# A change to a kernel

A Trainium2 kernel in raw Bass. Each change is traced through the code before it is run; then its result is given, and at the end why.

## The inputs

The reference program's inputs, by name, type and shape:

~~~text
x: float32 [8, 256, 256]
ctx_2048: float32 [8, 256, 512]
itok_Bx1_68_817: int32 [8, 1]
mask_BxS2_fk1: float32 [8, 256]
mask_BxS2_ik0: int32 [8, 256]
mask_BxS2_if0: int32 [8, 256]
L0_attn_wq_w: float32 [256, 256]
L0_attn_wk_w: float32 [256, 256]
L0_attn_wv_w: float32 [256, 256]
L0_attn_q_norm_w: float32 [256]
L0_attn_k_norm_w: float32 [256]
L0_attn_alpha_w: float32 [1, 16384]
L0_attn_theta_w: float32 [1, 16384]
L0_attn_eta_w: float32 [1, 16384]
L0_attn_mem_w0: float32 [512, 256]
L0_attn_mem_w1: float32 [256, 512]
L0_attn_mem_ln_w: float32 [256]
L0_xattn_W_src: float32 [512, 512]
L0_xattn_b_src: float32 [512]
L0_xattn_W_tgt: float32 [256, 256]
L0_xattn_b_tgt: float32 [256]
L0_xattn_W_out: float32 [256, 512]
L0_xattn_b_out: float32 [256]
L0_ffn_Wg: float32 [8, 256, 256]
L0_ffn_Wu: float32 [8, 256, 256]
L0_ffn_Wd: float32 [8, 256, 256]
L0_ffn_Wr: float32 [256, 8]
L0_ffn_temperature: float32 [1]
L1_attn_W_toP: float32 [256, 128]
L1_attn_W_U: float32 [256, 128, 4]
L1_attn_W_F: float32 [256, 128]
L1_attn_W_V: float32 [128, 4]
L1_attn_W_lam: float32 [128, 64]
L1_attn_B_mat: float32 [128, 64]
L1_attn_C_mat: float32 [64, 128]
L1_attn_W_fromP: float32 [128, 256]
L1_xattn_b: float32 [256]
L1_ffn_router_w: float32 [32, 256]
L1_ffn_router_bias: float32 [32]
L1_ffn_gate_w: float32 [32, 128, 256]
L1_ffn_up_w: float32 [32, 128, 256]
L1_ffn_down_w: float32 [32, 256, 128]
L1_ffn_sgate_w: float32 [512, 256]
L1_ffn_sup_w: float32 [512, 256]
L1_ffn_sdown_w: float32 [256, 512]
L2_attn_Wq: float32 [256, 256]
L2_attn_Wk: float32 [256, 256]
L2_attn_Wv: float32 [256, 256]
L2_attn_Wo: float32 [256, 256]
L2_attn_ln_w: float32 [256]
L2_attn_ln_b: float32 [256]
L2_xattn_b: float32 [1]
L2_ffn_w_gate: int32 [768, 256]
L2_ffn_w_up: int32 [768, 256]
L2_ffn_w_down: int32 [256, 768]
L3_attn_Wq: float32 [256, 256]
L3_attn_bq: float32 [256]
L3_attn_Wk: float32 [256, 256]
L3_attn_bk: float32 [256]
L3_attn_Wv: float32 [256, 256]
L3_attn_bv: float32 [256]
L3_attn_Wo: float32 [256, 256]
L3_attn_bo: float32 [256]
L3_attn_Wq_lsr: float32 [16, 16, 32]
L3_attn_Wk_lsr: float32 [16, 16, 32]
L3_xattn_W_in: float32 [256, 256]
L3_xattn_b_in: float32 [256]
L3_xattn_g_res: float32 [256]
L3_xattn_g_init: float32 [512]
L3_ffn_w1: float32 [256, 1024]
L3_ffn_b1: float32 [1024]
L3_ffn_w2: float32 [1024, 256]
L3_ffn_b2: float32 [256]
~~~

## The kernel

This version passes the check below. Parts that the changes do not touch are left out, as marked.

~~~python
import math
from contextlib import ExitStack
from itertools import chain
import numpy as np
import concourse.bass as bass
from concourse import mybir
F32 = mybir.dt.float32
I32 = mybir.dt.int32
ALU = mybir.AluOpType
ACT = mybir.ActivationFunctionType
AX = mybir.AxisListType
P = 128
B, S, D = 8, 256, 256
N = B * S
NT = N // P
NG = 4
GT = N // NG
NEG = -1.0e30
PHASES = tuple(range(12))
MISC = [("ident", 128), ("ones", 128), ("half0", 128), ("half1", 128), ("tri", 128), ("iota", 256),
        ("pcol", 2), ("m16", 8), ("m32", 4), ("evo", 512), ("causal", 256), ("mhalf", 16)]
WCOLS = {
    0: [("wq", 512), ("wk", 512), ("wv", 512), ("gw", 768), ("qn", 256), ("kn", 256)],
    1: [("wsrc", 2048), ("wtgt", 512), ("wout", 1024), ("bk", 2), ("bt", 2), ("bv", 256), ("bo", 256)],
    2: [("wr", 16), ("temp", 1)],
    3: [("wp", 256), ("wu", 1024), ("wf", 256), ("wv", 4), ("wlam", 64), ("bm", 64), ("cm", 128), ("wfrom", 256)],
    4: [("b", 256)],
# ... lines 28 to 31 left out
    9: [("wq", 512), ("wk", 512), ("wv", 512), ("wo", 512), ("bq", 2), ("bk", 2), ("bv", 256), ("bo", 256),
        ("lq", 256), ("lk", 256)],
    10: [("win", 512), ("bin", 256), ("gres", 256), ("ginit", 256), ("lt", 512)],
    11: [("w1", 2048), ("w2", 2048), ("b1", 8), ("b2", 256)],
}
STATE = [("w0T", 1024), ("w1", 1024), ("w1T", 1024), ("ln", 256)]
def total(cols):
    return sum(c for _, c in cols)
class Engine:
    def __init__(self, sem):
        self.sem, self.n, self.items, self.seen = sem, 0, [], {}
    def wait(self, *after):
        for t in after:
            if t is None:
                continue
            if isinstance(t, list):
                self.wait(*t)
                continue
            sem, v = t
            if self.seen.get(sem.name, 0) < v:
                self.seen[sem.name] = v
                self.items.append((None, sem, v))
    def __call__(self, fn, *after, inc=True):
        self.wait(*after)
        if inc:
            self.n += 1
        self.items.append((fn, self.sem if inc else None, 1))
        return (self.sem, self.n) if inc else None
    def now(self):
        return (self.sem, self.n) if self.n else None
    def play(self, eng):
        for fn, sem, v in self.items:
            if fn is None:
                eng.wait_ge(sem, v)
            else:
                ins = fn(eng)
                if sem is not None:
                    ins.then_inc(sem, v)
class Flow:
    def __init__(self, sem):
        self.sem, self.n = sem, 0
class Slot:
    def __init__(self, ap):
        self.ap, self.free, self.done = ap, None, None
class Ring:
    def __init__(self, aps):
        self.slots, self.i = [a if isinstance(a, Slot) else Slot(a) for a in aps], 0
    def take(self):
        s = self.slots[self.i % len(self.slots)]
        self.i += 1
        return s
def program(nc, a, out):
    with ExitStack() as ctx:
        def sb(name, cols):
            return ctx.enter_context(nc.sbuf_tensor(name, [P, cols], F32))
        def sem(name):
            return ctx.enter_context(nc.semaphore(name))
        V, A, G, T, SP = (Engine(sem(n)) for n in ("s_dve", "s_act", "s_pool", "s_pe", "s_sp"))
        banks = [Slot(ctx.enter_context(nc.psum_tensor(f"ps{i}", [P, 512], F32))[:, :]) for i in range(8)]
        X = sb("X", NT * D)[:, :].rearrange("p (t d) -> p t d", d=D)
        XN = sb("XN", NT * D)[:, :].rearrange("p (t d) -> p t d", d=D)
        XT = sb("XT", 2 * N)[:, :].rearrange("p (k n) -> p k n", k=2)
        RING = sb("RING", 16 * 768)
        WA = [sb("WA0", 4608), sb("WA1", 4608)]
        CST = sb("CST", total(MISC))
        SML = sb("SML", 1024)
        SCRN = 14848
        SCR = sb("SCR", SCRN)
        def carve(t, cols):
            o, d = 0, {}
            for n, c in cols:
                d[n] = t[:, o:o + c]
                o += c
            return d
        C = carve(CST, MISC)
        ident, ones = C["ident"], C["ones"]
        def scratch(start=0):
            at = [start]
            def get(cols):
                at[0] += cols
                assert at[0] <= SCRN, at[0]
                return SCR[:, at[0] - cols:at[0]]
            return get
# ... lines 115 to 117 left out
        f_d = [Flow(sem(f"f_d{i}")) for i in range(4)]
        f_o = Flow(sem("f_o"))
        def dma(flow, dst, src, *after):
            flow.n += 16
            SP.wait(*after)
            SP.items.append((lambda e: e.dma_start(dst, src), flow.sem, 16))
            return (flow.sem, flow.n)
        def mm(ps, lhsT, rhs, start, stop, *after, inc=False):
            return T(lambda e: e.matmul(ps, lhsT, rhs, start=start, stop=stop), *after, inc=inc)
        def group(ps, pairs, *after, inc=True):
            for i, (l, r) in enumerate(pairs):
                t = mm(ps, l, r, i == 0, i == len(pairs) - 1, *(after if i == 0 else ()),
                       inc=inc and i == len(pairs) - 1)
            return t
        def tr(ps, src, *after, inc=False):
            return T(lambda e: e.transpose(ps, src, ident), *after, inc=inc)
        def tt(q, o, i0, i1, op, *after):
            return q(lambda e: e.tensor_tensor(o, i0, i1, op), *after)
        def ts(q, o, i0, s1, s2, op0, op1, *after):
            if op1 is None:
                return q(lambda e: e.tensor_scalar(o, i0, s1, None, op0), *after)
            return q(lambda e: e.tensor_scalar(o, i0, s1, s2, op0, op1), *after)
        def stt(o, i0, s, i1, op0, op1, *after):
            return V(lambda e: e.scalar_tensor_tensor(o, i0, s, i1, op0, op1), *after)
        def ttr(o, i0, i1, scale, init, op0, op1, acc, *after):
            return V(lambda e: e.tensor_tensor_reduce(out=o, in0=i0, in1=i1, scale=scale, scalar=init, op0=op0,
                                                      op1=op1, accum_out=acc), *after)
        def act(o, i, f, *after, bias=0.0, scale=1.0, acc=None):
            if acc is None:
                return A(lambda e: e.activation(o, i, f, bias=bias, scale=scale), *after)
            return A(lambda e: e.activation(o, i, f, bias=bias, scale=scale, accum_out=acc), *after)
        def cp(q, o, i, *after):
            if q is A:
                return A(lambda e: e.activation(o, i, ACT.Copy), *after)
            return q(lambda e: e.tensor_copy(o, i), *after)
        def red(o, i, op, *after, absolute=False):
            if absolute:
                return V(lambda e: e.tensor_reduce(o, i, AX.X, op, apply_absolute_value=True), *after)
            return V(lambda e: e.tensor_reduce(o, i, AX.X, op), *after)
        def inv_root(o, i, scale, eps, *after):
            n = o.shape[1]
            t = ts(G, o, i, scale, eps, ALU.mult, ALU.add, *after)
            return tt(G, o, o, C["mhalf"][:, 0:n], ALU.pow, t)
        def bc(ap, n):
            return ap.unsqueeze(2).to_broadcast([P, ap.shape[1], n])
        def rows(ap, n):
            return ap.unsqueeze(1).to_broadcast([P, n, ap.shape[1]])
        copies = [0]
        def evac(o, i, *after):
            copies[0] += 1
            return cp(A if copies[0] % 2 else V, o, i, *after)
        def barrier():
            t = [q.now() for q in (V, A, G, T)]
            for q in (V, A, G, T, SP):
                q.wait(t)
            return t
        W = {}
        w_tok = {}
        def load_weights(p, *after):
            if p > 11 or p not in PHASES:
                return
            W[p] = carve(WA[p % 2], WCOLS[p])
            n = total(WCOLS[p])
            if n:
                dst = WA[p % 2][:, 0:n]
                w_tok[p] = dma(f_w[p], dst.bitcast(I32) if p == 8 else dst, a[f"w{p}"], *after)
            else:
                w_tok[p] = None
# ... lines 186 to 189 left out
        sml = SML[:, 160:1024]
        def stats(src, t, eps, *after):
            for i in range(t, t + 4):
                u = V(lambda e, i=i: e.bn_stats(st6[:, i, :], src[:, i, :]), *after)
                u = V(lambda e, i=i: e.bn_aggr(mv[:, i, :], st6[:, i, :]), u)
            return inv_root(rstd[:, t:t + 4], mv[:, t:t + 4, 1], 1.0, eps, u)
        class Norm:
            def __init__(self, turn):
                self.tx, self.tn, self.turn, self.age, self.rs = [None] * NG, [None] * NT, turn, {}, {}
            def ready(self, g, *after):
                self.age[g] = 0
                self.rs[g] = stats(X, 4 * g, 1e-5, V.now(), *after)
            def scale(self, g):
                if self.tn[4 * g] is None:
                    for i in range(4 * g, 4 * g + 4):
                        self.tn[i] = ts(V, XN[:, i, :], X[:, i, :], mv[:, i, 0:1], rstd[:, i:i + 1], ALU.subtract,
                                        ALU.mult, self.rs[g])
            def flip(self, g):
                if self.turn and self.tx[g] is None:
                    self.tx[g] = turn_tiles(XN, g, ring_now[0], self.tn[4 * g + 3])
            def tick(self):
                for g in self.age:
                    self.age[g] += 1
                    if self.age[g] == 1:
                        self.scale(g)
                    if self.age[g] == 3:
                        self.flip(g)
            def __getitem__(self, g):
                self.scale(g)
                self.flip(g)
                return self.tx[g]
        class Store:
            def ready(self, g, *after):
                dma(f_o, out[:, 4 * g:4 * g + 4, :], X[:, 4 * g:4 * g + 4, :], *after)
            def scale(self, g):
                pass
            tick = lambda self: None
        ring_now, now, nxt = [None], [None], [None]
        def begin(ring):
            ring_now[0] = ring
            return now[0], now[0].tn
        def tick():
            now[0].tick()
            nxt[0].tick()
        def final(g, *after):
            if g == NG - 1:
                if isinstance(nxt[0], Norm):
                    for i in range(NG - 1):
                        nxt[0][i]
                barrier_tok[0] = barrier()
            nxt[0].ready(g, *after)
            if g == NG - 1:
                nxt[0].scale(g)
        barrier_tok = [None]
        def turn_tiles(src, g, ring, *after):
            done = []
            for k in range(2):
                b = ring.take()
                for i in range(4):
                    t = tr(b.ap[:, i * P:(i + 1) * P], src[:, 4 * g + i, k * P:(k + 1) * P], b.free, *after, inc=i == 3)
                b.free = evac(XT[:, k, g * GT:(g + 1) * GT], b.ap, t)
                done.append(b.free)
            return done
        def tok(t):
            return slice(t * P, (t + 1) * P)
        def psum(*which):
            return Ring([banks[i] for i in which])
        def l0_attn(w, tw):
            R = psum(*range(8))
# ... lines 259 to 274 left out
            XC = WA[1][:, 0:4096].rearrange("p (k n) -> p k n", k=2)
# ... lines 276 to 287 left out
            def gate_sums(t):
                for k in range(3):
                    j = junk_v.take()
                    j.free = tp[0] = ttr(j.ap[:, 0:256], XN[:, t, :], gw[:, k, :], 1.0, 0.0, ALU.mult, ALU.add,
                                         pp[:, k, t:t + 1], tn[t], tw, j.free)
            def gated(b, dst, t, *after):
                s = sgr.take()
                n = dst.shape[-1]
                u = act(s.ap[:, 0:n], b.ap[:, 0:n], ACT.Sigmoid, t, s.free)
                s.free = b.free = u = tt(V, dst, s.ap[:, 0:n], b.ap[:, 0:n], ALU.mult, u, *after)
                return u
# ... lines 299 to 330 left out
            QT = kT
# ... lines 332 to 357 left out
            R, RG, RF = psum(6, 7), psum(0, 1, 2, 3, 4), psum(5)
# ... lines 359 to 365 left out
            def lay(n):
                for _ in range(n):
                    next(fill)
# ... lines 369 to 393 left out
            SG = sgh[:, 0:2048].rearrange("p (j n) -> p j n", j=4)
            H = sgh[:, 2048:4096].rearrange("p (j n) -> p j n", j=4)
            HT = XN[:, 0:8, :].rearrange("p t d -> p (t d)").rearrange("p (m n) -> p m n", m=4)
            XF = XN[:, 8:16, :].rearrange("p t d -> p (t d)")
            YN, DY = (XF[:, o:o + 1024].rearrange("p (j n) -> p j n", j=4) for o in (0, 1024))
            DD = get(1024).rearrange("p (j n) -> p j n", j=4)
            DN = get(1024).rearrange("p (j n) -> p j n", j=4)
            DYT = get(1024).rearrange("p (k n) -> p k n", k=2)
# ... lines 402 to 542 left out
            R, RQ = psum(0, 1, 2, 3, 4), psum(6, 7)
# ... lines 544 to 557 left out
            def hidden(g):
                ht = HTs.take()
                tH = []
                for m in range(4):
                    b = R.take()
                    t = group(b.ap, [(w0T[:, k, tok(m)], QT[:, k, g * GT:(g + 1) * GT]) for k in range(2)],
                              b.free, tqT[g], t_w0)
                    tH.append(gated(b, ht.ap[:, m, :], t, ht.free))
                held[g] = (ht, tH)
# ... lines 567 to 605 left out
        def attend(get, nh, dk, dh, prep, q_of, k_of, v_of, mask_of, qscale, scale, post, causal=False):
            RS, RT, RO = psum(0, 1), psum(2, 3), psum(4, 5)
            QM = Ring([get(256) for _ in range(4)])
            SM = Ring([get(512).rearrange("p (q k) -> p q k", q=2) for _ in range(4)])
            PB = Ring([get(512).rearrange("p (q k) -> p q k", q=2) for _ in range(4)])
            PT = Ring([get(512).rearrange("p (k q) -> p k q", k=2) for _ in range(3)])
            MX = Ring([sml[:, 4 * i:4 * i + 4] for i in range(6)])
            RW = Ring([sml[:, 32 + 32 * i:32 + 32 * i + 2 * nh] for i in range(2)])
            RC = Ring([sml[:, 96 + 32 * i:96 + 32 * i + 2 * nh] for i in range(2)])
# ... lines 615 to 621 left out
            def finish(g):
                for _ in g:
                    pass
            def mask_q(b, h):
                if h == 0:
                    finish(preps[b])
                src, tq = q_of(b, h)
                d = QM.take()
                qm[(b, h)] = (d, ts(G, d.ap, src, hm[:, h % per:h % per + 1], qscale, ALU.mult, ALU.mult, d.free, tq))
# ... lines 631 to 717 left out
        def group_end():
            while ended:
                b, u = ended.pop(0)
                if b % 2:
                    final(b // 2, u)
        def unturn(o, rc, nh, OTs, OB, R, fr, t, v):
            dh = 256 // nh
            o.free = u = evac(OTs.rearrange("p k s -> p (k s)"), o.ap, t, fr.get("ots"))
            yield
            r = R.take()
            for q in range(2):
                for k in range(2):
                    t = tr(r.ap[:, q * 256 + k * P:q * 256 + (k + 1) * P], OTs[:, k, tok(q)], r.free, u, inc=k + q == 2)
            fr["ots"] = t
            r.free = rc.free = fr["scaled"] = tt(
                V, OB.rearrange("p q (h d) -> p q h d", d=dh), r.ap.rearrange("p (q h d) -> p q h d", q=2, d=dh),
                rc.ap.rearrange("p (h q) -> p q h", q=2).unsqueeze(3).to_broadcast([P, 2, nh, dh]), ALU.mult, t, v, fr.get("ob"))
        def project(OB, OT, R, fr):
            r = R.take()
            for k in range(2):
                for q in range(2):
                    t = tr(r.ap[:, k * 256 + q * P:k * 256 + (q + 1) * P], OB[:, q, tok(k)], r.free, fr["scaled"],
                           inc=k + q == 2)
            fr["ob"] = t
            r.free = fr["turned"] = evac(OT.rearrange("p k s -> p (k s)"), r.ap, t, fr.get("ot"))
        def by_two(get, n, cols, inner):
            return Ring([get(cols).rearrange("p (k s) -> p k s", k=inner) for _ in range(n)])
        def l0_xattn(w, tw):
            R = psum(6, 7)
# ... lines 747 to 756 left out
            CT = by_two(get, 2, 1024, 4)
            KB, QB, VB = (by_two(get, 2, 512, 2) for _ in range(3))
            OB, OT, OTs = (get(512).rearrange("p (k s) -> p k s", k=2) for _ in range(3))
            ld, cur, fr = {}, {}, {}
            def load(b):
                c = CT.take()
                ld[b] = (c, dma(f_d[1 + b % 2], c.ap, a["ctxT"][:, b, :, :], c.free))
# ... lines 764 to 799 left out
            def q_of(b, h):
                return cur[b][1].ap[:, h // 4, :], cur[b][4]
            def k_of(b, h):
                return cur[b][0].ap[:, h // 4, :], cur[b][3]
            def v_of(b, h):
                return [cur[b][2].ap[:, k, 32 * h:32 * h + 32] for k in range(2)], cur[b][5]
# ... lines 806 to 826 left out
        def ctx_attention(w, tw, nh):
            R = psum(6, 7)
# ... lines 829 to 847 left out
            KB, VB = (by_two(get, 2, 512, 2) for _ in range(2))
            if nh == 16:
                VM = Ring([get(1024).rearrange("p (e k s) -> p e k s", e=2, k=2) for _ in range(2)])
            OB, OTs = (get(512).rearrange("p (k s) -> p k s", k=2) for _ in range(2))
            ld, cur, fr = {}, {}, {}
            def load(b):
                k, v = KB.take(), VB.take()
                dma(f_d[1 + b % 2], k.ap, a["ctxT"][:, b, 0:2, :], k.free)
                ld[b] = (k, v, dma(f_d[1 + b % 2], v.ap, a["ctx"][:, 2 * b:2 * b + 2, 256:512], v.free))
# ... lines 857 to 860 left out
            def prep(b):
                k, v, tl = ld[b]
                if nh == 16:
                    m = VM.take()
                    for e in range(2):
                        tv = tt(G, m.ap[:, e, :, :], v.ap, rows(evo[:, e, :], 2), ALU.mult, tl, m.free)
                        yield
                    v.free = tv
                    cur[b] = (k, m, tl, tv)
                else:
                    cur[b] = (k, v, tl, tl)
                yield
            def q_of(b, h):
                return XT[:, h * dh // P, b * 256:(b + 1) * 256], tx[b // 2]
            def k_of(b, h):
                return cur[b][0].ap[:, h * dh // P, :], cur[b][2]
            def v_of(b, h):
                c = 32 * (h * dh // 32)
                v = cur[b][1].ap
                return [(v[:, h % 2, k, c:c + 32] if nh == 16 else v[:, k, c:c + 32]) for k in range(2)], cur[b][3]
            def post(b, o, rc, t, v):
                for s in cur[b][0:2]:
                    s.free = t
                if b + 2 < B:
                    load(b + 2)
                yield
                yield from unturn(o, rc, nh, OTs, OB, R, fr, t, v)
                xx = X[:, 2 * b:2 * b + 2, :]
                fr["ob"] = tt(G, xx, xx, OB, ALU.add, fr["scaled"], tn[2 * b + 1])
                ended.append((b, fr["ob"]))
                if nh == 8 and 8 in PHASES and 2 <= b:
                    dequantise(b - 2, 6)
            attend(get, nh, dh, dh, prep, q_of, k_of, v_of, lambda b, q: (am3[:, b, :], t_am), float(dh ** -0.5), 1.0,
                   post)
        def units(items, weight, tx, get, nh, t0=None, relu=None, lag=1, hb=2, bg=None, last=False, start=None):
            RG, RU, RD = psum(0, 1), psum(2, 3), psum(4, 5, 6, 7)
            ring_now[0] = RD
            HB = Ring([get(512 * nh).rearrange("p (m n) -> p m n", m=nh) for _ in range(hb)])
            SB = Ring([get(512) for _ in range(2)])
# ... lines 900 to 957 left out
        def ring_expert(name, n, per, *after):
            s0 = (n * per) % 16
            flow = f_r[s0]
            return dma(flow, RING[:, s0 * 768:(s0 + per) * 768], a[name][:, n, :], *after)
        l0e = {}
        def load_l0_experts(which, *after):
            if 2 in PHASES:
                for n in which:
                    l0e[n] = ring_expert("l0e", n, 2, *after)
        l1e = {}
        def load_l1_experts(*after):
            if 5 in PHASES:
                for n in range(16):
                    l1e[n] = ring_expert("l1e", n, 1, *after)
        def top_mask(vals, n, k, mask, *after):
            m8 = sml[:, 600:728].rearrange("p (t e) -> p t e", e=8)
            for t in range(NT):
                u = V(lambda e, t=t: e.max(m8[:, t, :], vals[:, t, 0:n]), *after)
                if t % 8 == 7:
                    yield
            u = V(lambda e: e.memset(m8[:, :, k:8], -1.0), u)
            for t in range(NT):
                u2 = V(lambda e, t=t: e.match_replace(mask[:, t, :], m8[:, t, :], vals[:, t, :], -2.0), u)
                if t % 8 == 7:
                    yield
            return ts(V, mask, mask, -2.0, None, ALU.is_equal, None, u2)
        def l0_ffn(w, tw):
            R = psum(4, 5, 6, 7)
# ... lines 986 to 1044 left out
        def l1_attn(w, tw):
            R = psum(*range(8))
# ... lines 1047 to 1052 left out
            FG = Ring([get(512) for _ in range(2)])
            TT = Ring([get(512) for _ in range(2)])
# ... lines 1055 to 1093 left out
        def l1_ffn(w, tw):
            R = psum(4, 5, 6, 7)
# ... lines 1096 to 1139 left out
                def done(t, n=n):
                    if n < 16:
                        l1e[n + 16] = ring_expert("l1e", n + 16, 1, t)
                        items[n + 16][3].append(l1e[n + 16])
# ... lines 1144 to 1172 left out
        def quantise_weights(work):
            for n in ("wq", "wk", "wv", "wo"):
                w4 = W[6][n].rearrange("p (b n) -> p b n", n=128)
                w6[n] = yield from quantise(w4, w4, 4, E4, work, w_tok[6])
                yield
        def l2_attn(w, tw):
            R = RG = psum(*range(8))
# ... lines 1180 to 1216 left out
            def batch(b_, i):
# ... lines 1218 to 1220 left out
                QK = parts["qk"].rearrange("p (q c n) -> p q c n", q=2, c=2)
                QR = wk[0].ap[:, 1024:2048].rearrange("p (q c n) -> p q c n", q=2, c=2)
                QKT = parts["qkt"].rearrange("p (c k s) -> p c k s", c=2, k=2)
                VB, PB, PT, OB, OT = (parts[n].rearrange("p (k s) -> p k s", k=2) for n in ("v", "p", "pt", "o", "ot"))
# ... lines 1225 to 1264 left out
                for q in range(2):
                    u2 = act(PB[:, q, :], s3[:, q, :], ACT.Exp, u, st.free, bias=m[:, 2 + q:3 + q], scale=1.0 / 16,
                             acc=rw[:, q:q + 1])
                b.free = u2
                yield
                ur = V(lambda e, rw=rw: e.reciprocal(rw[:, 2:4], rw[:, 0:2]), u2)
                b = R.take()
                for k in range(2):
                    for q in range(2):
                        t = tr(b.ap[:, k * 256 + q * P:k * 256 + (q + 1) * P], PB[:, q, tok(k)], b.free, u2,
                               inc=k + q == 2)
                b.free = u = cp(A, parts["pt"], b.ap, t, st.free)
                yield
                b = R.take()
# ... lines 1279 to 1290 left out
                for k in range(2):
                    for q in range(2):
                        t = tr(b.ap[:, k * 256 + q * P:k * 256 + (q + 1) * P], OB[:, q, tok(k)], b.free, u,
                               inc=k + q == 2)
                b.free = u = cp(A, parts["ot"], b.ap, t, st.free)
                yield
                b = R.take()
# ... lines 1298 to 1300 left out
                st.free = t
                xx = X[:, 2 * b_:2 * b_ + 2, :].rearrange("p t d -> p (t d)")
                b.free = u = tt(V, xx, xx, b.ap, ALU.add, t)
                if b_ % 2:
                    final(b_ // 2, u)
            groups = [[group_of(g) for g in (i, i + 2)] for i in range(2)]
            running, b_ = [], 0
            while b_ < B or running:
                for chain in groups:
                    if chain and next(chain[0], "end") == "end":
                        chain.pop(0)
                for g in running[:]:
                    if next(g, "end") == "end":
                        running.remove(g)
                tick()
                if b_ < B and len(running) < 4 and b_ // 2 in tx:
                    running.append(batch(b_, b_ % 4))
                    b_ += 1
        l2w = {}
        def dequantise(n, parts):
            c = 4608 // parts
            l2w[0] = ts(G, RING[:, n * c:(n + 1) * c], W[8]["wi"].bitcast(I32)[:, n * c:(n + 1) * c],
                        float(np.float32(1.0 / 127.0)), None, ALU.mult, None, w_tok[8])
        def l2_ffn(w, tw):
            R = psum(*range(8))
            get = scratch()
            tx, tn = begin(R)
            if not l2w:
                dequantise(0, 1)
            wf = RING[:, 0:4608]
            wg = wf[:, 0:1536].rearrange("p (k n) -> p k n", k=2)
            wu = wf[:, 1536:3072].rearrange("p (k n) -> p k n", k=2)
            wd = wf[:, 3072:4608].rearrange("p (m n) -> p m n", m=6)
            units([(lambda k, m: wg[:, k, tok(m)], lambda k, m: wu[:, k, tok(m)], lambda m: wd[:, m, :], l2w[0], None,
                    None)], None, tx, get, 6, t0=tn[-1], last=True)
        def l3_attn(w, tw):
            R = psum(6, 7)
            get = scratch()
            tx, tn = begin(R)
            w3 = {n: w[n].rearrange("p (k n) -> p k n", k=2) for n in ("wq", "wk", "wv", "wo")}
            lsr = {"wq": w["lq"].rearrange("p (k n) -> p k n", k=2), "wk": w["lk"].rearrange("p (k n) -> p k n", k=2)}
            F = by_two(get, 2, 512, 2)
            QB, KB = (Ring([RING[:, o + 1024 * i:o + 1024 * (i + 1)].rearrange("p (m s) -> p m s", m=4) for i in range(2)])
                      for o in (8192, 10240))
            VM = Ring([get(1024).rearrange("p (e k s) -> p e k s", e=2, k=2) for _ in range(2)])
            VB = by_two(get, 1, 512, 2)
            OB, OT, OTs = (get(512).rearrange("p (k s) -> p k s", k=2) for _ in range(3))
            evo = C["evo"].rearrange("p (e s) -> p e s", e=2)
            cur, fr = {}, {}
            def prep(b):
                tx[b // 2]
                sl = slice(b * 256, (b + 1) * 256)
                slots, tqk = [], []
                for n, bias, ring in (("wq", "bq", QB), ("wk", "bk", KB)):
                    f, dst = F.take(), ring.take()
                    r = R.take()
                    for m in range(2):
                        t = group(r.ap[:, m * 256:(m + 1) * 256], [(w3[n][:, k, tok(m)], XT[:, k, sl]) for k in range(2)],
                                  r.free, tx[b // 2], tw)
                    for m in range(2):
# ... lines 1361 to 1381 left out
                for m in range(2):
                    t = group(r.ap[:, m * 256:(m + 1) * 256],
                              [(XT[:, i, tok(2 * b + m)], w3["wv"][:, i, :]) for i in range(2)], r.free)
                r.free = u = tt(V, v.ap, r.ap.rearrange("p (k s) -> p k s", k=2), rows(w["bv"], 2), ALU.add, t, v.free)
                for e in range(2):
                    v.free = u2 = tt(G, vm.ap[:, e, :, :], v.ap, rows(evo[:, e, :], 2), ALU.mult, u, vm.free)
                cur[b] = (slots[1], slots[0], vm, tqk[0], tqk[1], u2)
            def q_of(b, h):
                return cur[b][1].ap[:, h // 4, :], cur[b][3]
            def k_of(b, h):
                return cur[b][0].ap[:, h // 4, :], cur[b][4]
            def v_of(b, h):
                c = 32 * (h // 2)
                return [cur[b][2].ap[:, h % 2, k, c:c + 32] for k in range(2)], cur[b][5]
            def post(b, o, rc, t, v):
# ... lines 1397 to 1403 left out
                xx = X[:, 2 * b:2 * b + 2, :]
                ub = tt(G, xx, xx, rows(w["bo"], 2), ALU.add, tn[2 * b + 1], tw)
                r = R.take()
                for q in range(2):
                    t = group(r.ap[:, q * 256:(q + 1) * 256], [(OT[:, k, tok(q)], w3["wo"][:, k, :]) for k in range(2)],
                              r.free, fr["turned"])
                fr["ot"] = t
                xx = xx.rearrange("p t d -> p (t d)")
                r.free = u = tt(V, xx, xx, r.ap, ALU.add, t, ub)
                ended.append((b, u))
            cm = C["causal"]
            attend(get, 16, 32, 16, prep, q_of, k_of, v_of, lambda b, q: (cm[:, 128:256] if q == 0 else cm, None), 1.0,
                   1.0 / math.sqrt(32.0), post, causal=True)
        def l3_xattn(w, tw):
            R = psum(*range(8))
            get = scratch()
            CX = get(8192).rearrange("p (t f) -> p t f", f=512)
            t_c = dma(f_d[1], CX, a["ctx"], tw)
            li = get(16).bitcast(I32)
            t_l = dma(f_d[0], li, a["if0_col"])
            _, tn = begin(R)
            junk = Ring([get(512) for _ in range(2)])
            ss1, r1, ss2, r2 = (sml[:, o:o + 16] for o in (0, 16, 32, 48))
            tx = []
            for g in range(NG):
                for i in range(4 * g, 4 * g + 4):
                    q = junk.take()
                    q.free = u = act(q.ap[:, 0:256], XN[:, i, :], ACT.Square, tn[i], q.free, acc=ss1[:, i:i + 1])
                u = inv_root(r1[:, 4 * g:4 * g + 4], ss1[:, 4 * g:4 * g + 4], 1.0 / 256, 1e-5, u)
                for i in range(4 * g, 4 * g + 4):
                    u2 = stt(XN[:, i, :], XN[:, i, :], r1[:, i:i + 1], w["gres"], ALU.mult, ALU.mult, u, tw)
                tx.append(turn_tiles(XN, g, R, u2))
            logp = np.float32(-0.001)
            dt = np.float32(-np.log(-np.expm1(logp)))
            c1, c2 = float(np.float32(1.0) / dt), float(dt * np.exp(logp))
            for i in range(NT):
                q = junk.take()
                q.free = u = act(q.ap, CX[:, i, :], ACT.Square, t_c, q.free, acc=ss2[:, i:i + 1])
            u = inv_root(r2, ss2, 1.0 / 512, 1e-5, u)
            for i in range(NT):
                v = stt(CX[:, i, 0:256], CX[:, i, 0:256], r2[:, i:i + 1], w["ginit"], ALU.mult, ALU.mult, u)
            t_u = ts(V, CX[:, :, 0:256], CX[:, :, 0:256], c1, c2, ALU.mult, ALU.mult, v)
            lf, be = sml[:, 64:80], sml[:, 80:112].rearrange("p (b h s) -> p b h s", h=2, s=2)
            lfv = lf.rearrange("p (b h) -> p b h", h=2)
            u = cp(V, lf, li, t_l)
            b = R.take()
            pc = b.ap[:, 0:16].rearrange("p (b h) -> p b h", h=2)
            mm(pc[:, :, 0], C["tri"], lfv[:, :, 0], True, True, u, b.free)
            mm(pc[:, :, 1], C["tri"], lfv[:, :, 1], True, False)
            t = mm(pc[:, :, 1], ones, lfv[:, :, 0], False, True, inc=True)
            u = ts(V, be[:, :, :, 0], pc, -1.0, None, ALU.add, None, t)
            u = ts(V, be[:, :, :, 1], pc, 255.0, None, ALU.add, None, t)
            b.free = u
            SEL = get(512).rearrange("p (h n) -> p h n", h=2)
            OH = get(512).rearrange("p (h n) -> p h n", h=2)
            PL = get(256)
            CN = get(256)
            DP = get(512).rearrange("p (h d) -> p h d", h=2)
            lt = w["lt"].rearrange("p (h s) -> p h s", h=2)
            win = w["win"].rearrange("p (k n) -> p k n", k=2)
            iota = C["iota"]
            prev = None
            for b_ in range(B):
                for h in range(2):
                    v = ts(V, OH[:, h, :], iota, be[:, b_, h, 0:1], None, ALU.is_equal, None, u, prev)
                    v = stt(OH[:, h, :], iota, be[:, b_, h, 1:2], OH[:, h, :], ALU.is_equal, ALU.add, v)
                b = R.take()
                t = group(b.ap[:, 0:256], [(ones, OH[:, h, :]) for h in range(2)], b.free, v)
                b.free = v = ts(V, CN, b.ap[:, 0:256], 1.0, None, ALU.min, None, t)
                v = V(lambda e: e.tensor_tensor_scan(PL, onesrow, CN, -1.0, ALU.mult, ALU.add), v, t_onesrow)
                v = ts(V, PL, PL, 0.0, 255.0, ALU.max, ALU.min, v)
                for h in range(2):
                    v2 = ts(V, SEL[:, h, :], PL, C["pcol"][:, h:h + 1], None, ALU.is_equal, None, v, prev)
                b = R.take()
                for h in range(2):
                    t = group(b.ap[:, h * 256:(h + 1) * 256],
                              [(lt[:, i, tok(h)], CX[:, 2 * b_ + i, 0:256]) for i in range(2)], b.free, t_u, tw)
                b.free = v3 = cp(A, DP.rearrange("p h d -> p (h d)"), b.ap, t, prev)
                b = R.take()
                for h in range(2):
                    t = group(b.ap[:, h * 256:(h + 1) * 256],
                              [(SEL[:, i, tok(h)], DP[:, i, :]) for i in range(2)]
                              + [(XT[:, k, tok(2 * b_ + h)], win[:, k, :]) for k in range(2)], b.free, v2, v3, tx)
                ub = tt(G, X[:, 2 * b_:2 * b_ + 2, :], X[:, 2 * b_:2 * b_ + 2, :], rows(w["bin"], 2), ALU.add, tn[-1], tw)
                xx = X[:, 2 * b_:2 * b_ + 2, :].rearrange("p t d -> p (t d)")
                b.free = v = tt(V, xx, xx, b.ap, ALU.add, t, ub)
                prev = [T.now()]
                tick()
                if b_ % 2:
                    final(b_ // 2, v)
        def l3_ffn(w, tw):
            R = psum(*range(8))
            get = scratch()
            tx, tn = begin(R)
            w1 = w["w1"].rearrange("p (k n) -> p k n", k=2)
            w2 = w["w2"].rearrange("p (m n) -> p m n", m=8)
            for g in range(NG):
                ub = tt(G, X[:, 4 * g:4 * g + 4, :], X[:, 4 * g:4 * g + 4, :], rows(w["b2"], 4), ALU.add, tn[-1], tw)
            units([(lambda k, m: w1[:, k, tok(m)], None, lambda m: w2[:, m, :], tw, None, None)], None, tx, get, 8, t0=ub,
                  relu=w["b1"], last=True)
        t_x = [dma(f_x[g], X[:, 4 * g:4 * g + 4, :], a["x"][:, 4 * g:4 * g + 4, :]) for g in range(NG)]
        t_c = dma(f_c, CST[:, :], a["cst"])
        for q in (V, A, G, T):
            q.wait(t_c)
        nhalf, onesrow = sml[:, 863:864], SML[:, 1024 - 2 - 256:1024 - 2]
        t_half = V(lambda e: e.memset(nhalf, 0.5))
        t_onesrow = V(lambda e: e.memset(onesrow, 1.0))
        layers = [l0_attn, l0_xattn, l0_ffn, l1_attn, ctx_attention, l1_ffn, l2_attn, ctx_attention, l2_ffn, l3_attn,
                  l3_xattn, l3_ffn]
        load_weights(PHASES[0])
        nxt[0] = Norm(PHASES[0] not in (6, 10))
        ring_now[0] = psum(*range(8))
        for g in range(NG):
            nxt[0].ready(g, t_x[g])
            if g:
                nxt[0][g - 1]
        nxt[0].scale(NG - 1)
        barrier_tok[0] = t_x
        for n, p in enumerate(PHASES):
            t = barrier_tok[0]
            now[0] = nxt[0]
            nxt[0] = Norm(PHASES[n + 1] not in (6, 10)) if n + 1 < len(PHASES) else Store()
            if n + 1 < len(PHASES) and p != 0:
                load_weights(PHASES[n + 1], t)
            if p == 1:
                load_l0_experts(range(5), t)
            if p == 2:
                load_l0_experts(range(8) if n == 0 else range(5, 8), t)
            if p == 3 or (p in (4, 5) and n == 0):
                load_l1_experts(t)
            if p == 4:
                layers[p](W[p], w_tok[p], 16)
            elif p == 7:
                layers[p](W[p], w_tok[p], 8)
            else:
                layers[p](W[p], w_tok[p])
        SP.wait((f_o.sem, f_o.n))
        block = ctx.enter_context(nc.Block())
        @block.sync
        def _(e):
            SP.play(e)
        @block.vector
        def _(e):
            V.play(e)
        @block.scalar
        def _(e):
            A.play(e)
        @block.gpsimd
        def _(e):
            G.play(e)
        @block.tensor
        def _(e):
            T.play(e)
def constants():
    p = np.arange(P)
    c = {
        "ident": np.eye(P),
        "ones": np.ones((P, P)),
        "half0": np.repeat((p < 64)[:, None], P, 1),
        "half1": np.repeat((p >= 64)[:, None], P, 1),
        "tri": p[:, None] <= p[None, :],
        "iota": np.repeat(np.arange(256)[None, :], P, 0),
        "pcol": np.stack([p, p + 128], 1),
        "m16": p[:, None] // 16 == np.arange(8)[None, :],
        "m32": p[:, None] // 32 == np.arange(4)[None, :],
        "evo": np.repeat((np.arange(256)[None, :] // 16 % 2 == np.arange(2)[:, None]).reshape(1, 512), P, 0),
        "causal": np.concatenate([np.zeros((P, P)), np.where(p[None, :] > p[:, None], NEG, 0.0)], 1),
        "mhalf": np.full((P, 16), -0.5),
    }
    return np.concatenate([np.asarray(c[n], np.float32).reshape(P, w) for n, w in MISC], 1)
def rope_tables():
    half = 128
    freq = (np.float32(10000.0) ** (-np.arange(half, dtype=np.float32) / np.float32(half))).astype(np.float32)
    ang = np.arange(256, dtype=np.float32)[:, None] * freq[None, :]
    sin, cos = np.sin(ang).astype(np.float32), np.cos(ang).astype(np.float32)
    cc = np.concatenate([cos, cos], 1)
    ss = np.concatenate([-sin, sin], 1)
    return [x.reshape(2, P, 256).transpose(1, 0, 2).reshape(P, 512) for x in (cc, ss)]
def decay_table():
    logp = np.float32(-0.001)
    dt = np.float32(-np.log(-np.expm1(logp)))
    dec = float(np.exp(-dt))
    i, s = np.arange(256)[:, None], np.arange(256)[None, :]
    m = np.where(s >= i, dec ** np.maximum(s - i, 0).astype(np.float64), 0.0)
    m = np.where(m < 1e-37, 0.0, m).astype(np.float32)
    return m.reshape(2, P, 256).transpose(1, 0, 2).reshape(P, 512)
def kernel(**inputs):
# ... lines 1591 to 1593 left out
    def km(w):
        k, n = w.shape
        return w.reshape(k // P, P, n).transpose(1, 0, 2).reshape(P, -1)
    def row(v):
        return np.repeat(np.asarray(v).reshape(1, -1), P, 0)
    def col(v):
        return np.asarray(v).reshape(-1, P).T
    def cat(*parts):
        return np.ascontiguousarray(np.concatenate(parts, 1))
    def lsr(w):
        z = np.zeros((P, 2, P), np.float32)
        for h in range(16):
            r, m = (h % 8) * 16, h // 8
            z[r:r + 16, m, 32 * (h % 4):32 * (h % 4) + 32] = w[h]
        return z.reshape(P, 256)
    def tiles(x):
        return np.ascontiguousarray(x.reshape(NT, P, -1).transpose(1, 0, 2))
    gates = [np.tile(i[f"L0_attn_{n}_w"].reshape(64, 256), (2, 1)) for n in ("alpha", "theta", "eta")]
    cc, ss = rope_tables()
    wu = i["L1_attn_W_U"].transpose(0, 2, 1).reshape(256, 512)
    arrays = {
        "x": tiles(i["x"]),
        "cst": constants(),
        "ctx": tiles(i["ctx_2048"]),
        "ctxT": np.ascontiguousarray(i["ctx_2048"].transpose(2, 0, 1).reshape(4, P, B, S).transpose(1, 2, 0, 3)),
        "fk1_row": row(i["mask_BxS2_fk1"]),
# ... lines 1620 to 1654 left out
    for n, v in arrays.items():
        v = np.ascontiguousarray(v)
        feed[f"in_{n}"] = v
        aps[n] = nc.dram_tensor(f"in_{n}", v.shape, mybir.dt.from_np(v.dtype), kind="ExternalInput").ap()
    out = nc.dram_tensor("out_0", (P, NT, D), F32, kind="ExternalOutput").ap()
# ... lines 1660 to 1664 left out
~~~

## The check

Each version is built for the chip and then run in the instruction-level simulator with its race detector on. The run must end, and the outputs must be finite and agree with the reference within bounds. A version can fail by a data race, a semaphore race, a deadlock, NaN or inf, wrong values, a read of memory that it has not written, or a refusal by the build. The simulator fills memory that was never written with NaN and refuses most reads of bytes that still belong to an earlier tile. The race detector takes semaphore waits and drains, with what follows from them, as order. Queue order serves between TensorE's matmuls and transposes, except in the row-tile case below; on another engine it does not order a compute instruction's write after an earlier compute instruction's read, whatever the distance. It also counts as data races, when nothing orders them, two engines on one PSUM bank and 32-partition quadrant, reads included; two matmuls from different row tiles of one tiling mode into one bank and quadrant; and two Pool instructions in which different Q7 cores both read or both write the same 16 partitions, the cores being counted from each operand's start partition. A wait on an engine's compute instruction covers its earlier compute instructions. Most reads of SBUF or PSUM bytes last written under another tensor's name are refused, padding included.

## Change 1, to the kernel above

~~~diff
--- before.py
+++ after.py
@@ -18,7 +18,7 @@
 NEG = -1.0e30
 PHASES = tuple(range(12))
 MISC = [("ident", 128), ("ones", 128), ("half0", 128), ("half1", 128), ("tri", 128), ("iota", 256),
-        ("pcol", 2), ("m16", 8), ("m32", 4), ("evo", 512), ("causal", 256), ("mhalf", 16)]
+        ("pcol", 2), ("m16", 8), ("m32", 4), ("evo", 512), ("causal", 256), ("mhalf", 16), ("onesrow", 256)]
 WCOLS = {
     0: [("wq", 512), ("wk", 512), ("wv", 512), ("gw", 768), ("qn", 256), ("kn", 256)],
     1: [("wsrc", 2048), ("wtgt", 512), ("wout", 1024), ("bk", 2), ("bt", 2), ("bv", 256), ("bo", 256)],
@@ -1344,6 +1344,7 @@
                       for o in (8192, 10240))
             VM = Ring([get(1024).rearrange("p (e k s) -> p e k s", e=2, k=2) for _ in range(2)])
             VB = by_two(get, 1, 512, 2)
+            junk = Ring([get(512)])
             OB, OT, OTs = (get(512).rearrange("p (k s) -> p k s", k=2) for _ in range(3))
             evo = C["evo"].rearrange("p (e s) -> p e s", e=2)
             cur, fr = {}, {}
@@ -1411,38 +1412,40 @@
                 xx = xx.rearrange("p t d -> p (t d)")
                 r.free = u = tt(V, xx, xx, r.ap, ALU.add, t, ub)
                 ended.append((b, u))
+                if 10 in PHASES:
+                    for t in range(2 * b, 2 * b + 2):
+                        context_power(t, junk)
             cm = C["causal"]
             attend(get, 16, 32, 16, prep, q_of, k_of, v_of, lambda b, q: (cm[:, 128:256] if q == 0 else cm, None), 1.0,
                    1.0 / math.sqrt(32.0), post, causal=True)
+        CX = RING[:, 0:8192].rearrange("p (t f) -> p t f", f=512)
+        cx = {}
+        ss2, r2 = sml[:, 736:752], sml[:, 752:768]
+        def load_context(*after):
+            cx["loaded"] = dma(f_d[3], CX, a["ctx"], *after)
+        def context_power(t, junk):
+            q = junk.take()
+            q.free = cx[t] = act(q.ap, CX[:, t, :], ACT.Square, cx["loaded"], q.free, acc=ss2[:, t:t + 1])
         def l3_xattn(w, tw):
             R = psum(*range(8))
             get = scratch()
-            CX = get(8192).rearrange("p (t f) -> p t f", f=512)
-            t_c = dma(f_d[1], CX, a["ctx"], tw)
             li = get(16).bitcast(I32)
             t_l = dma(f_d[0], li, a["if0_col"])
-            _, tn = begin(R)
-            junk = Ring([get(512) for _ in range(2)])
-            ss1, r1, ss2, r2 = (sml[:, o:o + 16] for o in (0, 16, 32, 48))
-            tx = []
-            for g in range(NG):
-                for i in range(4 * g, 4 * g + 4):
-                    q = junk.take()
-                    q.free = u = act(q.ap[:, 0:256], XN[:, i, :], ACT.Square, tn[i], q.free, acc=ss1[:, i:i + 1])
-                u = inv_root(r1[:, 4 * g:4 * g + 4], ss1[:, 4 * g:4 * g + 4], 1.0 / 256, 1e-5, u)
-                for i in range(4 * g, 4 * g + 4):
-                    u2 = stt(XN[:, i, :], XN[:, i, :], r1[:, i:i + 1], w["gres"], ALU.mult, ALU.mult, u, tw)
-                tx.append(turn_tiles(XN, g, R, u2))
+            tx, tn = begin(R)
+            junk = Ring([get(512)])
+            ss1, r1 = sml[:, 0:16], sml[:, 16:32]
+            OH, SEL, DP = (Ring([get(512).rearrange("p (h n) -> p h n", h=2) for _ in range(2)]) for _ in range(3))
+            PL, CN = (Ring([get(256) for _ in range(2)]) for _ in range(2))
+            gi = get(256)
+            lt = w["lt"].rearrange("p (h s) -> p h s", h=2)
+            win = w["win"].rearrange("p (k n) -> p k n", k=2)
+            iota = C["iota"]
+            for t in range(NT):
+                if t not in cx:
+                    context_power(t, junk)
             logp = np.float32(-0.001)
             dt = np.float32(-np.log(-np.expm1(logp)))
             c1, c2 = float(np.float32(1.0) / dt), float(dt * np.exp(logp))
-            for i in range(NT):
-                q = junk.take()
-                q.free = u = act(q.ap, CX[:, i, :], ACT.Square, t_c, q.free, acc=ss2[:, i:i + 1])
-            u = inv_root(r2, ss2, 1.0 / 512, 1e-5, u)
-            for i in range(NT):
-                v = stt(CX[:, i, 0:256], CX[:, i, 0:256], r2[:, i:i + 1], w["ginit"], ALU.mult, ALU.mult, u)
-            t_u = ts(V, CX[:, :, 0:256], CX[:, :, 0:256], c1, c2, ALU.mult, ALU.mult, v)
             lf, be = sml[:, 64:80], sml[:, 80:112].rearrange("p (b h s) -> p b h s", h=2, s=2)
             lfv = lf.rearrange("p (b h) -> p b h", h=2)
             u = cp(V, lf, li, t_l)
@@ -1452,45 +1455,71 @@
             mm(pc[:, :, 1], C["tri"], lfv[:, :, 1], True, False)
             t = mm(pc[:, :, 1], ones, lfv[:, :, 0], False, True, inc=True)
             u = ts(V, be[:, :, :, 0], pc, -1.0, None, ALU.add, None, t)
-            u = ts(V, be[:, :, :, 1], pc, 255.0, None, ALU.add, None, t)
-            b.free = u
-            SEL = get(512).rearrange("p (h n) -> p h n", h=2)
-            OH = get(512).rearrange("p (h n) -> p h n", h=2)
-            PL = get(256)
-            CN = get(256)
-            DP = get(512).rearrange("p (h d) -> p h d", h=2)
-            lt = w["lt"].rearrange("p (h s) -> p h s", h=2)
-            win = w["win"].rearrange("p (k n) -> p k n", k=2)
-            iota = C["iota"]
-            prev = None
-            for b_ in range(B):
+            b.free = t_be = ts(V, be[:, :, :, 1], pc, 255.0, None, ALU.add, None, t)
+            t_r2 = inv_root(r2, ss2, 1.0 / 512, 1e-5, [cx[t] for t in range(NT)])
+            t_gi = ts(V, gi, w["ginit"], c1, c2, ALU.mult, ALU.mult, tw)
+            tx, held = {}, {}
+            def residual(g):
+                for i in range(4 * g, 4 * g + 4):
+                    q = junk.take()
+                    q.free = u = act(q.ap[:, 0:256], XN[:, i, :], ACT.Square, tn[i], q.free, acc=ss1[:, i:i + 1])
+                r = inv_root(r1[:, 4 * g:4 * g + 4], ss1[:, 4 * g:4 * g + 4], 1.0 / 256, 1e-5, u)
+                for i in range(4 * g, 4 * g + 4):
+                    ub = tt(G, X[:, i, :], X[:, i, :], w["bin"], ALU.add, tn[i], tw)
+                yield
+                for i in range(4 * g, 4 * g + 4):
+                    u = stt(XN[:, i, :], XN[:, i, :], r1[:, i:i + 1], w["gres"], ALU.mult, ALU.mult, r, tw)
+                yield
+                tx[g] = (turn_tiles(XN, g, R, u), ub)
+            def marks(b_):
+                oh, pl, cn, sel, dp = OH.take(), PL.take(), CN.take(), SEL.take(), DP.take()
                 for h in range(2):
-                    v = ts(V, OH[:, h, :], iota, be[:, b_, h, 0:1], None, ALU.is_equal, None, u, prev)
-                    v = stt(OH[:, h, :], iota, be[:, b_, h, 1:2], OH[:, h, :], ALU.is_equal, ALU.add, v)
-                b = R.take()
-                t = group(b.ap[:, 0:256], [(ones, OH[:, h, :]) for h in range(2)], b.free, v)
-                b.free = v = ts(V, CN, b.ap[:, 0:256], 1.0, None, ALU.min, None, t)
-                v = V(lambda e: e.tensor_tensor_scan(PL, onesrow, CN, -1.0, ALU.mult, ALU.add), v, t_onesrow)
-                v = ts(V, PL, PL, 0.0, 255.0, ALU.max, ALU.min, v)
+                    v = ts(V, oh.ap[:, h, :], iota, be[:, b_, h, 0:1], None, ALU.is_equal, None, t_be, oh.free)
                 for h in range(2):
-                    v2 = ts(V, SEL[:, h, :], PL, C["pcol"][:, h:h + 1], None, ALU.is_equal, None, v, prev)
+                    v = stt(oh.ap[:, h, :], iota, be[:, b_, h, 1:2], oh.ap[:, h, :], ALU.is_equal, ALU.add, v)
+                for i in range(2 * b_, 2 * b_ + 2):
+                    uc = stt(CX[:, i, 0:256], CX[:, i, 0:256], r2[:, i:i + 1], gi, ALU.mult, ALU.mult, t_r2, t_gi)
+                yield
+                b = R.take()
+                oh.free = t = group(b.ap[:, 0:256], [(ones, oh.ap[:, h, :]) for h in range(2)], b.free, v)
+                b.free = v = ts(V, cn.ap, b.ap[:, 0:256], 1.0, None, ALU.min, None, t, cn.free)
+                cn.free = v = V(lambda e: e.tensor_tensor_scan(pl.ap, onesrow, cn.ap, -1.0, ALU.mult, ALU.add), v, pl.free)
                 b = R.take()
                 for h in range(2):
                     t = group(b.ap[:, h * 256:(h + 1) * 256],
-                              [(lt[:, i, tok(h)], CX[:, 2 * b_ + i, 0:256]) for i in range(2)], b.free, t_u, tw)
-                b.free = v3 = cp(A, DP.rearrange("p h d -> p (h d)"), b.ap, t, prev)
+                              [(lt[:, i, tok(h)], CX[:, 2 * b_ + i, 0:256]) for i in range(2)], b.free, uc, tw)
+                b.free = v3 = cp(A, dp.ap.rearrange("p h d -> p (h d)"), b.ap, t, dp.free)
+                v = ts(V, pl.ap, pl.ap, 0.0, 255.0, ALU.max, ALU.min, v)
+                for h in range(2):
+                    pl.free = v = ts(V, sel.ap[:, h, :], pl.ap, C["pcol"][:, h:h + 1], None, ALU.is_equal, None, v, sel.free)
+                held[b_] = (sel, dp, v, v3)
+            def add(b_):
+                sel, dp, v, v3 = held.pop(b_)
+                t_x, ub = tx[b_ // 2]
                 b = R.take()
                 for h in range(2):
                     t = group(b.ap[:, h * 256:(h + 1) * 256],
-                              [(SEL[:, i, tok(h)], DP[:, i, :]) for i in range(2)]
-                              + [(XT[:, k, tok(2 * b_ + h)], win[:, k, :]) for k in range(2)], b.free, v2, v3, tx)
-                ub = tt(G, X[:, 2 * b_:2 * b_ + 2, :], X[:, 2 * b_:2 * b_ + 2, :], rows(w["bin"], 2), ALU.add, tn[-1], tw)
+                              [(sel.ap[:, i, tok(h)], dp.ap[:, i, :]) for i in range(2)]
+                              + [(XT[:, k, tok(2 * b_ + h)], win[:, k, :]) for k in range(2)], b.free, v, v3, t_x)
+                sel.free = dp.free = t
                 xx = X[:, 2 * b_:2 * b_ + 2, :].rearrange("p t d -> p (t d)")
                 b.free = v = tt(V, xx, xx, b.ap, ALU.add, t, ub)
-                prev = [T.now()]
-                tick()
                 if b_ % 2:
                     final(b_ // 2, v)
+            rs = chain(*(residual(g) for g in range(NG)))
+            ms = {b_: marks(b_) for b_ in range(B)}
+            for s in range(2):
+                next(ms[s])
+                next(rs)
+            for b_ in range(B):
+                for _ in ms[b_]:
+                    pass
+                for _ in range(2):
+                    next(rs, None)
+                if b_ + 2 < B:
+                    next(ms[b_ + 2])
+                add(b_)
+                tick()
         def l3_ffn(w, tw):
             R = psum(*range(8))
             get = scratch()
@@ -1505,9 +1534,8 @@
         t_c = dma(f_c, CST[:, :], a["cst"])
         for q in (V, A, G, T):
             q.wait(t_c)
-        nhalf, onesrow = sml[:, 863:864], SML[:, 1024 - 2 - 256:1024 - 2]
+        nhalf, onesrow = sml[:, 863:864], C["onesrow"]
         t_half = V(lambda e: e.memset(nhalf, 0.5))
-        t_onesrow = V(lambda e: e.memset(onesrow, 1.0))
         layers = [l0_attn, l0_xattn, l0_ffn, l1_attn, ctx_attention, l1_ffn, l2_attn, ctx_attention, l2_ffn, l3_attn,
                   l3_xattn, l3_ffn]
         load_weights(PHASES[0])
@@ -1531,6 +1559,8 @@
                 load_l0_experts(range(8) if n == 0 else range(5, 8), t)
             if p == 3 or (p in (4, 5) and n == 0):
                 load_l1_experts(t)
+            if 10 in PHASES and (p == 9 or p == 10 and n == 0):
+                load_context(t)
             if p == 4:
                 layers[p](W[p], w_tok[p], 16)
             elif p == 7:
@@ -1569,6 +1599,7 @@
         "evo": np.repeat((np.arange(256)[None, :] // 16 % 2 == np.arange(2)[:, None]).reshape(1, 512), P, 0),
         "causal": np.concatenate([np.zeros((P, P)), np.where(p[None, :] > p[:, None], NEG, 0.0)], 1),
         "mhalf": np.full((P, 16), -0.5),
+        "onesrow": np.ones((P, 256)),
     }
     return np.concatenate([np.asarray(c[n], np.float32).reshape(P, w) for n, w in MISC], 1)
 def rope_tables():
~~~

### Trace

1. The diff, in order.
   - `MISC` gains `onesrow` (256 columns of `CST`).
   - `l3_attn` gets a one-slot `junk` of 512 SCR columns, and its `post` calls `context_power` for two tiles.
   - `CX` moves from SCR to `RING[:, 0:8192]`. `ss2, r2` move to sml 736:768. The load moves to `f_d[3]`.
   - `l3_xattn` is rewritten with two-slot rings OH, SEL, DP, PL, CN, a `gi` row, and generators `residual` and `marks` plus `add`. `tick()` now comes after `final`.
   - The `onesrow` memset goes, `load_context(t)` is called at p == 9, and `constants()` gains the ones.

2. Space.
   - `CST` was 1694 columns and is now 1950.
   - Columns: X, XN, XT 12288; RING 12288; WA 9216; CST 1950; SML 1024; SCR 14848. Sum 51614, or 206456 bytes, against about 208 KiB usable (the Trainium skill's SBUF page gives 224 KiB less 16 KiB scratch). It fits with about 6,400 bytes over, and the growth is 1024 bytes.
   - SCR in phase 9: F 1024, VM 2048, VB 512, junk 512, three 512s make 5632. `attend` prints 6656 more, giving 12288. `l0_xattn` prints 6656 before the same `attend`, so anything unprinted inside `attend` already fits on a larger base than 5632.
   - SCR in phase 10: 16 + 512 + 3072 + 1024 + 256 = 4880. Fits.

3. Is `onesrow` written before it is read? It arrives with `t_c` on `CST`, and V waits for `t_c` before anything else. `constants()` iterates `MISC` in order and supplies (P, 256). The old row at SML 766:1022 overlapped `m8` (SML 760:888); the new place is written by nobody else, so dropping `t_onesrow` loses no order.

4. Does the CX load overwrite live RING bytes? Phase 8 reads RING 0:4608 as weights. `load_context(t)` takes `barrier_tok[0]`, made in `final(3)` of phase 8 from the counts of V, A, G and T, after the last down product. SP waits on it. In phase 9, QB is 8192:10240 and KB 10240:12288, so CX ends where QB begins. Parts of `l3_attn` are left out; the printed RING users are disjoint.

5. Semaphore of the load. `load` in the context layers uses `f_d[1 + b % 2]`, and `f_d[0]` carries `li`. Any earlier user of `f_d[3]` is unprinted. The printed token is cumulative, and no second in-flight transfer on it shows.

6. `context_power`.
   - For b = 0 it handles t = 0, 1; for b = 7, t = 14, 15. A waits on `cx["loaded"]`, writes the junk slot under its own previous token, and writes `ss2[:, t:t+1]`.
   - Could the b = 7 pair fall after the phase barrier, while phase 10 reuses SCR? `ended.append((b, u))` is followed by both calls with no yield, and `group_end` issues `final` from outside. They precede the barrier.
   - The loop variable `t` shadows the parameter of `post`, at its end. Helper lambdas bind their own arguments.
   - sml 736:768 lay inside the old `onesrow` (606:862) and outside `m8` (600:728). No printed user remains there.

7. `li` is now SCR 0:16 and its DMA has no `after`. Does it race with phase 9's F slot? SP items play in order, and `barrier()` put waits for all four compute engines into SP before this DMA. Closed by `for q in (V, A, G, T, SP): q.wait(t)`.

8. Arithmetic. Before: CX·r2·ginit·c1·c2. Now `gi` = ginit·c1·c2 and CX·r2·gi. Same value up to rounding. `inv_root(r2, ...)` waits the sixteen tokens, since `wait` unpacks lists. V's in-place CX write waits `t_r2`, behind G, behind A's squares, behind the DMA. `t_gi` covers `gi`.

9. Does `tx[g]` exist when `add(2g)` runs? `residual` has two yields, and `chain` runs a finished generator's tail together with the next one's first part. Calls 1 and 2 are group 0 stages one and two. At b_ = 0, call 3 turns group 0 and starts group 1, call 4 is its second stage. b_ = 1: call 5 turns group 1. b_ = 2: call 7 turns group 2. b_ = 3: call 9 turns group 3. Needed at b_ = 0, 2, 4, 6. `next(rs, None)` absorbs the end.

10. `residual` hazards.
   - A squares XN after `tn[i]`; G makes r1 after A; V rewrites XN after `r`, so write follows read.
   - G adds `bin` to X after `tn[i]`, the V instruction that last read that X tile. The last `ub` covers the earlier three.
   - The transposes wait `u`. XT evacuation waits the T token; phase 9 readers are behind the barrier.

11. Ring reuse in `marks`.
   - marks(2) takes slot 0 of all five rings at b_ = 0, before `add(0)` has set `sel.free` and `dp.free`. Does it capture stale tokens? Its first stage writes only OH and CX; `oh.free` was set by marks(0)'s second stage. `sel.free` and `dp.free` are evaluated in the second stage, run at b_ = 2, after `add(0)`. Then V and A wait on T's token.
   - marks(7), started at b_ = 5, finishes at b_ = 7, after `add(5)`. Same order.
   - The scan lambda names `pl` and `cn` late, but each generator has its own frame and never rebinds them. CN is rewritten after `cn.free`, PL after `pl.free`.
   - Same-engine V chains: both OH compares precede the first `stt`, which waits the second compare; clamp waits scan; SEL waits clamp. The token kept covers both SEL halves. The vector page warns that DRAIN does not make a read after write safe; each has its wait.

12. Banks. All eight Slot objects are shared, so `b.free` carries across phases and into `turn_tiles`. Each `take` is filled at once, with no yield between, and `b.free` is set to the reader. The pc bank frees on the last `be` write, which also covers the first.

13. The next Norm. At b_ = 1, `final(0)` then `tick()` gives age 1, and `scale(0)` writes XN group 0. Readers were A's squares and T's transposes; V has waited on `add(1)`'s T token, later than those transposes, and on `r`. Flip at the third tick evacuates into XT group 0 behind newer T transposes, so after add(0) and add(1). At b_ = 7, `final(3)` flips group 2 and makes the barrier; the tick after it finds `tn[12]` set and does nothing. No `residual` work is left by then.

14. Legality. Pool touches only SBUF; the matmul outputs are 256 fp32 columns in one bank; V's PSUM inputs are one per instruction; `X[:, i, :]` and `w["bin"]` are both [P, 256].

15. Weighing. No printed line yields a fault. The riskiest new access is the reuse of SEL and DP slots taken two batches ahead, closed by `sel.free = dp.free = t` in `add`, read only in the second stage. Next is the CX load over phase 8's weights, closed by the barrier token. The remaining doubt is unseen lines using `f_d[3]`, RING or sml 736:768. The forecast is that it passes.

Verdict before the run: it passes the check (chance of passing: 86 in 100).

### Result

The version passed the check.

## Why change 1 passed

A near version produced NaN or inf:

~~~text
NonfiniteError: SCR has 14362 nonfinite elements, 43.829345703125%
~~~

From that version to this one:

~~~diff
--- before.py
+++ after.py
@@ -19,5 +19,5 @@
 PHASES = tuple(range(12))
 MISC = [("ident", 128), ("ones", 128), ("half0", 128), ("half1", 128), ("tri", 128), ("iota", 256),
-        ("pcol", 2), ("m16", 8), ("m32", 4), ("evo", 512), ("causal", 256), ("mhalf", 16)]
+        ("pcol", 2), ("m16", 8), ("m32", 4), ("evo", 512), ("causal", 256), ("mhalf", 16), ("onesrow", 256)]
 WCOLS = {
     0: [("wq", 512), ("wk", 512), ("wv", 512), ("gw", 768), ("qn", 256), ("kn", 256)],
@@ -1484,6 +1484,5 @@
                 oh.free = t = group(b.ap[:, 0:256], [(ones, oh.ap[:, h, :]) for h in range(2)], b.free, v)
                 b.free = v = ts(V, cn.ap, b.ap[:, 0:256], 1.0, None, ALU.min, None, t, cn.free)
-                cn.free = v = V(lambda e: e.tensor_tensor_scan(pl.ap, onesrow, cn.ap, -1.0, ALU.mult, ALU.add), v, t_onesrow,
-                                pl.free)
+                cn.free = v = V(lambda e: e.tensor_tensor_scan(pl.ap, onesrow, cn.ap, -1.0, ALU.mult, ALU.add), v, pl.free)
                 b = R.take()
                 for h in range(2):
@@ -1536,7 +1535,6 @@
         for q in (V, A, G, T):
             q.wait(t_c)
-        nhalf, onesrow = sml[:, 863:864], SML[:, 1024 - 2 - 256:1024 - 2]
+        nhalf, onesrow = sml[:, 863:864], C["onesrow"]
         t_half = V(lambda e: e.memset(nhalf, 0.5))
-        t_onesrow = V(lambda e: e.memset(onesrow, 1.0))
         layers = [l0_attn, l0_xattn, l0_ffn, l1_attn, ctx_attention, l1_ffn, l2_attn, ctx_attention, l2_ffn, l3_attn,
                   l3_xattn, l3_ffn]
@@ -1602,4 +1600,5 @@
         "causal": np.concatenate([np.zeros((P, P)), np.where(p[None, :] > p[:, None], NEG, 0.0)], 1),
         "mhalf": np.full((P, 16), -0.5),
+        "onesrow": np.ones((P, 256)),
     }
     return np.concatenate([np.asarray(c[n], np.float32).reshape(P, w) for n, w in MISC], 1)
~~~

The easiest break is `onesrow`, because `ss2, r2 = sml[:, 736:752], sml[:, 752:768]` now holds the context powers. `sml` starts at column 160 of `SML`, so the pair takes `SML` 896:928. The old row was `SML[:, 1024 - 2 - 256:1024 - 2]`, 766:1022, which covers it. `onesrow = C["onesrow"]` moves the row into `CST`, filled by the constant load that V waits for. In the kernel before the change, `ss2` and `r2` sat at `sml` 32:64, outside the row.

The near version kept the old row. `context_power` then wrote sums of 512 squares into row positions 130:146, and the scan multiplies its running state by each. If those sums are near 512, about fourteen factors pass the fp32 range, so non-finite values start near position 143.

The message fits: 14362 at 43.829% is 14362 of 32768, one 128 by 256 tensor such as `PL`, or about 112 columns per partition, starting near 144. That the scan output is the tensor named is likely; the message gives only `SCR`. Every access was ordered, so waits could not help. The deciding rule comes from the code: two names carved from one buffer must not overlap while both are live.

On a chip. No chip run of this version is shown, and a pass in the simulator leaves that open.

The trace in hindsight. The forecast was right. Step 6 decided it, supported by step 3: `sml 736:768 lay inside the old onesrow (606:862)`, and the row's new home in `CST` has no other printed writer. The closing step ranked the SEL and DP slots and the CX load instead, and did not name this overlap. Steps 4, 5 and 6 rested partly on left-out lines of `l3_attn`, `l1_attn`, `l0_ffn` and the like; the pass settles the doubts about `f_d[3]`, `RING` and `sml` 736:768 for the checked run. Step 3 also noted that the old row overlapped `m8`; the kernel before the change has that overlap and passes the check, so it does not by itself give the non-finite values, and the new place removes it.

To carry over. When a change gives a new buffer hand-written offsets in a shared scratch tensor, convert every live name, including long-lived constants sliced through the parent tensor, to one base and compare the ranges; waits do not protect a constant that must survive the write.
